# A change to a kernel

A Trainium2 kernel in raw Bass. Each change is traced through the code before it is run; then its result is given, and at the end why.

## The inputs

From the reference program:

~~~python
kernel_name = 'mk_decoder_preln_d1_seqx_r8_e000d5'
~~~

The reference program's inputs, by name, type and shape:

~~~text
x: float32 [8, 128, 256]
ctx_1024: float32 [8, 128, 128]
fside_BxSx2_0: float32 [8, 128, 2]
L0_attn_Wq: float32 [2048, 256]
L0_attn_Wk: float32 [2048, 256]
L0_attn_Wv: float32 [2048, 256]
L0_attn_Wg: float32 [2048, 256]
L0_attn_Wo: float32 [256, 2048]
L0_attn_Ws1: float32 [16, 256]
L0_attn_Ws2: float32 [1024, 16]
L0_attn_bs2: float32 [1024]
L0_attn_g_norm_weight: float32 [128]
L0_xattn_Wq: float32 [256, 256]
L0_xattn_Wkv: float32 [128, 512]
L0_xattn_Wout: float32 [256, 256]
L0_xattn_bout: float32 [256]
L0_ffn_gate_w: float32 [8, 256]
L0_ffn_w1: float32 [8, 128, 256]
L0_ffn_w2: float32 [8, 256, 128]
L0_ffn_w3: float32 [8, 128, 256]
L0_ffn_sw1: float32 [128, 256]
L0_ffn_sw2: float32 [256, 128]
L0_ffn_sw3: float32 [128, 256]
~~~

## The kernel

This version passes the check below. Parts that the changes do not touch are left out, as marked.

~~~python
from contextlib import ExitStack
import numpy as np
import concourse.bass as bass
from concourse import mybir
F32 = mybir.dt.float32
F32R = mybir.dt.float32r
ALU = mybir.AluOpType
ACT = mybir.ActivationFunctionType
AX = mybir.AxisListType
P = 128
SEQS, TOK, DIM = 8, 128, 256
KC = DIM // P
ALL = SEQS * TOK
HALF = ALL // 2
EPS = 1e-5
HEADS, DK, SLOTS = 16, 128, 64
# ... lines 17 to 20 left out
QUAD = 32
C_TRI, C_TRIS, C_ID, C_COS, C_SIN, C_ONE, C_FREQ, C_BEFORE = 0, 128, 256, 384, 512, 640, 641, 645
C_ALL = C_BEFORE + 64
def constants():
# ... lines 25 to 34 left out
    c[[S_RANK, QUAD + S_RANK], C_ONE] = 1.0
# ... lines 36 to 43 left out
PLACE = {f: n for n, f in enumerate(FILLS)}
# ... lines 45 to 73 left out
    for step, n in order:
        if step in ("QKHI", "QKLO") and not split_qk or step in ("VGHI", "VGLO") and not split_vg:
            continue
        if (project if step in PROJECTING else attend):
# ... lines 78 to 84 left out
def split_product(pe, out, w_hi, w_lo, m_hi, m_lo, first=True, last=True):
    pe.matmul(out, w_hi, m_hi, start=first, stop=False)
    pe.matmul(out, w_hi, m_lo, start=False, stop=False)
    return pe.matmul(out, w_lo, m_hi, start=False, stop=last)
def bank(ps, a, b, k):
    return ps[:, a:b].rearrange("p (k c) -> p k c", k=k)
class Norm:
    def __init__(self, nc, ctx, banks, xs, hn, ht_hi, ht_lo, ident, name):
        sb = lambda n, s: ctx.enter_context(nc.sbuf_tensor(f"{name}_{n}", s, F32))
        sem = lambda n: ctx.enter_context(nc.semaphore(f"{name}_{n}"))
        self.banks, self.xs, self.hn, self.ht_hi, self.ht_lo, self.ident = banks, xs, hn, ht_hi, ht_lo, ident
        self.stats, self.mv = sb("stats", [P, SEQS, 6]), sb("mv", [P, SEQS, 2])
        self.var_eps, self.rstd, self.minus_half = sb("var_eps", [P, SEQS]), sb("rstd", [P, SEQS]), sb("minus_half", [P, SEQS])
        self.stats_done, self.mv_done, self.var_done = sem("stats_done"), sem("mv_done"), sem("var_done")
        self.half_set, self.rstd_done, self.hn_done = sem("half_set"), sem("rstd_done"), sem("hn_done")
        self.turned, self.hi_done, self.lo_done = sem("turned"), sem("hi_done"), sem("lo_done")
    def vector_norm(self, dve, x_in=None):
# ... lines 102 to 109 left out
        dve.tensor_scalar(self.var_eps[:, :], self.mv[:, :, 1], EPS, None, ALU.add).then_inc(self.var_done, 1)
        dve.wait_ge(self.rstd_done, 1)
        for b in range(SEQS):
            dve.tensor_scalar(self.hn[:, b, :], self.xs[:, b, :], self.mv[:, b, 0:1], self.rstd[:, b:b + 1],
                              ALU.subtract, ALU.mult).then_inc(self.hn_done, 1)
    def pool(self, pool):
        pool.memset(self.minus_half[:, :], -0.5).then_inc(self.half_set, 1)
        pool.wait_ge(self.half_set, 1)
        pool.wait_ge(self.var_done, 1)
        pool.tensor_tensor(self.rstd[:, :], self.var_eps[:, :], self.minus_half[:, :], ALU.pow).then_inc(self.rstd_done, 1)
    def tensor(self, pe):
        for half in range(2):
            pe.wait_ge(self.hn_done, 4 * half + 4)
            for kc in range(KC):
                for b in range(4):
                    mm = pe.transpose(self.banks[2 * half + kc][:, b * TOK:(b + 1) * TOK],
                                      self.hn[:, 4 * half + b, kc * P:(kc + 1) * P], self.ident)
                mm.then_inc(self.turned, 1)
    def scalar(self, act):
        for n in range(4):
            half, kc = n // 2, n % 2
            act.wait_ge(self.turned, n + 1)
            act.activation(self.ht_hi[:, kc, half * HALF:(half + 1) * HALF], self.banks[n][:, :], ACT.Copy).then_inc(self.hi_done, 1)
    def vector_low(self, dve):
        for n in range(4):
            half, kc = n // 2, n % 2
            cols = slice(half * HALF, (half + 1) * HALF)
# ... lines 137 to 139 left out
def slot_attention(nc, banks, xs, hn, ht_hi, ht_lo, con, x_in, a):
    tri, tris = con[:, C_TRI:C_TRI + TOK], con[:, C_TRIS:C_TRIS + TOK]
    ident, cos, sin = con[:, C_ID:C_ID + P], con[:, C_COS:C_COS + TOK], con[:, C_SIN:C_SIN + TOK]
    with ExitStack() as ctx:
        def sb(name, shape, dt=F32):
            return ctx.enter_context(nc.sbuf_tensor("sa_" + name, shape, dt))
        def sem(name):
            return ctx.enter_context(nc.semaphore("sa_" + name))
# ... lines 148 to 156 left out
        qt, kt = sb("qt", [P, 2, ALL]), sb("kt", [P, 2, ALL])
# ... lines 158 to 164 left out
        top, total, eps_t2 = sb("top", [P, 2, 4]), sb("total", [P, 4, 4]), sb("eps_t2", [P, 4, 4])
        ss, msq, rms = sb("ss", [P, 2, 4]), sb("msq", [P, 2, 4]), sb("rms", [P, 2, 4])
        minus_half = sb("minus_half", [P, 4])
        norm = Norm(nc, ctx, banks, xs, hn, ht_hi, ht_lo, ident, "norm1")
        con_in, ws1_in, ws2_in, gnorm_in, wo_in = sem("con_in"), sem("ws1_in"), sem("ws2_in"), sem("gnorm_in"), sem("wo_in")
        qk_in, vg_in = sem("qk_in"), sem("vg_in")
        ws1_hi_done, ws1_lo_done, ws2_hi_done, ws2_done = sem("ws1_hi_done"), sem("ws1_lo_done"), sem("ws2_hi_done"), sem("ws2_done")
        qk_hi_done, qk_lo_done, vg_hi_done, vg_lo_done = sem("qk_hi_done"), sem("qk_lo_done"), sem("vg_hi_done"), sem("vg_lo_done")
        u_ready, u_full_done, u_hi_done, us_done = sem("u_ready"), sem("u_full_done"), sem("u_hi_done"), sem("us_done")
        wo_scaled, zeros_set, half_set, pair_done = sem("wo_scaled"), sem("zeros_set"), sem("half_set"), sem("pair_done")
        fill, drain, summed = sem("fill"), sem("drain"), sem("summed")
        rope_parts, roped, v_done, th_done = sem("rope_parts"), sem("roped"), sem("v_done"), sem("th_done")
        es_t_done, es_done, log_done, enz_done = sem("es_t_done"), sem("es_done"), sem("log_done"), sem("enz_done")
        a_ready, e_ready, t_ready, w_ready = sem("a_ready"), sem("e_ready"), sem("t_ready"), sem("w_ready")
        o_ready, ot_ready, y_ready = sem("o_ready"), sem("ot_ready"), sem("y_ready")
        masked, scaled, topped, shifted = sem("masked"), sem("scaled"), sem("topped"), sem("shifted")
        totalled, eps_done, w2_done, msq_done = sem("totalled"), sem("eps_done"), sem("w2_done"), sem("msq_done")
        og_done, added = sem("og_done"), sem("added")
        exp_done, qet_done, squared, ogt_done = sem("exp_done"), sem("qet_done"), sem("squared"), sem("ogt_done")
        qe_done, rms_done = sem("qe_done"), sem("rms_done")
# ... lines 185 to 209 left out
        def _(pe):
            for s in (a_ready, e_ready, t_ready, w_ready, o_ready, ot_ready, y_ready):
                pe.sem_inc(s, LEAD)
# ... lines 213 to 217 left out
            for half in range(2):
                cols = slice(half * HALF, (half + 1) * HALF)
                for kc in range(KC):
                    mm = split_product(pe, banks[4 + half][:, :], ws1_hi[:, kc, :], ws1_lo[:, kc, :],
                                       ht_hi[:, kc, cols], ht_lo[:, kc, cols], kc == 0, kc == KC - 1)
                mm.then_inc(u_ready, 1)
            def run(i, attend, project, split_qk, split_vg):
                r = i + 1
                for step, n in turns(PE_ORDER, i, attend, project, split_qk, split_vg):
                    g = n
                    if step in PROJECTING:
                        place = PLACE[step, n]
                        ps = fills[place % 2]
# ... lines 231 to 234 left out
                    if step == "A":
# ... lines 236 to 238 left out
                        for u in range(4):
                            b, h = 2 * g + u // 2, u % 2
                            mm = pe.matmul(ps_a[:, u * TOK:(u + 1) * TOK], kt[:, h, b * TOK:(b + 1) * TOK],
                                           qt[:, h, b * TOK:(b + 1) * TOK], start=True, stop=True)
# ... lines 243 to 299 left out
                    elif step == "QK":
# ... lines 301 to 303 left out
                        cols, w = slice(c * HALF, (c + 1) * HALF), slice(j * DK, (j + 1) * DK)
                        for kc in range(KC):
                            mm = split_product(pe, ps[:, :], qk_hi[:, kc, w], qk_lo[:, kc, w],
                                               ht_hi[:, kc, cols], ht_lo[:, kc, cols], kc == 0, kc == KC - 1)
                        mm.then_inc(fill, 1)
                    elif step == "VG":
                        if n == 0:
                            pe.wait_ge(vg_lo_done, r + 1)
                        cols = slice(n * TOK, (n + 1) * TOK)
                        for kc in range(KC):
                            mm = split_product(pe, ps[:, :], ht_hi[:, kc, cols], ht_lo[:, kc, cols],
                                               vg_hi[:, kc, :], vg_lo[:, kc, :], kc == 0, kc == KC - 1)
                        mm.then_inc(fill, 1)
                    elif step == "ST":
                        pe.wait_ge(pair_done, r + 1)
                        pe.matmul(ps[:, :], ws2_pair[:, :], us[:, n * HALF:(n + 1) * HALF],
                                  start=True, stop=True).then_inc(fill, 1)
                    elif step == "SN":
                        for b in range(4):
                            mm = pe.matmul(ps[:, b * P:(b + 1) * P], us[:, (4 * n + b) * TOK:(4 * n + b + 1) * TOK],
                                           ws2_pair[:, :], start=True, stop=True)
                        mm.then_inc(fill, 1)
                    elif step == "CS":
                        pe.wait_ge(es_done, 2 * r + n + 1)
                        pe.matmul(ps[:, :], tri, es[:, 4 * n:4 * n + 4, :].rearrange("p b m -> p (b m)"),
# ... lines 329 to 333 left out
        def _(dve):
            for s in (masked, scaled, topped, shifted, totalled, eps_done, w2_done, msq_done, og_done, added):
                dve.sem_inc(s, LEAD)
# ... lines 337 to 343 left out
            for q in (1, 3):
                rows = slice(q * QUAD, (q + 1) * QUAD)
                dve.tensor_tensor(ws2[rows, :, :], ws2_raw[rows, :, :], ws2[rows, :, :].bitcast(F32), ALU.subtract).then_inc(ws2_done, 1)
            for half in range(2):
                cols = slice(half * HALF, (half + 1) * HALF)
                dve.wait_ge(u_ready, half + 1)
                dve.wait_ge(con_in, 16)
                dve.tensor_scalar(u_full[:, cols], banks[4 + half][:, :], con[:, C_ONE:C_ONE + 1], None, ALU.add).then_inc(u_full_done, 1)
                dve.wait_ge(u_full_done, half + 1)
                dve.tensor_copy(us[:, cols], u_full[:, cols]).then_inc(us_done, 1)
                dve.wait_ge(us_done, 2 * half + 1)
# ... lines 355 to 358 left out
            def run(i, attend, project, split_qk, split_vg):
                r = i + 1
                for step, n in turns(DVE_ORDER, i, attend, project, split_qk, split_vg):
                    g, s = n, n % 2
                    if step in PROJECTING:
                        ps = fills[PLACE[step, n] % 2]
                        dve.wait_ge(fill, filled(r, (step, n)))
                    if step == "A":
                        dve.wait_ge(a_ready, at(i, g))
                        dve.wait_ge(e_ready, at(i, g - 2))
                        dve.tensor_tensor(att[:, s, :, :], bank(ps_a, 0, 512, 4),
                                          tris.unsqueeze(1).to_broadcast([P, 4, TOK]), ALU.mult).then_inc(masked, 1)
                    elif step == "E":
# ... lines 372 to 374 left out
                        dve.tensor_tensor(okb[:, s, :, :], bank(ps_e, 0, 256, 4),
                                          enz[:, 2 * g:2 * g + 2, :].rearrange("p b (h m) -> p (b h) m", h=2), ALU.mult).then_inc(scaled, 1)
                        dve.wait_ge(scaled, at(i, g))
                        dve.tensor_reduce(top[:, s, :], okb[:, s, :, :], AX.X, ALU.max).then_inc(topped, 1)
                        dve.wait_ge(topped, at(i, g))
                        dve.tensor_tensor(okb[:, s, :, :], okb[:, s, :, :],
                                          top[:, s, :].unsqueeze(2).to_broadcast([P, 4, SLOTS]), ALU.subtract).then_inc(shifted, 1)
                    elif step == "SUM":
                        dve.wait_ge(exp_done, at(i, g))
                        dve.tensor_reduce(total[:, g, :], ex[:, s, :, :], AX.X, ALU.add).then_inc(totalled, 1)
# ... lines 385 to 388 left out
                    elif step == "W":
                        dve.wait_ge(w_ready, at(i, g))
                        dve.wait_ge(o_ready, at(i, g - 2))
                        dve.tensor_tensor(w2t[:, s, :, :], bank(ps_w, 0, 512, 4),
# ... lines 393 to 399 left out
                    elif step == "O":
# ... lines 401 to 403 left out
                        for u in range(4):
                            b, h = 2 * g + u // 2, u % 2
                            ins = dve.scalar_tensor_tensor(out=og[:, s, u, :], in0=ps_o[s][:, u * DK:(u + 1) * DK],
                                                           scalar=rms[:, s, u:u + 1], in1=gate[:, b, h * DK:(h + 1) * DK],
                                                           op0=ALU.mult, op1=ALU.mult)
                        ins.then_inc(og_done, 1)
                    elif step == "Y":
                        dve.wait_ge(y_ready, at(i, g))
                        dve.wait_ge(added, at(i, g - 1))
                        dve.tensor_tensor(xs[:, 2 * g:2 * g + 2, :], bank(ps_y, 0, 512, 2), xs[:, 2 * g:2 * g + 2, :],
                                          ALU.add).then_inc(added, 1)
                    elif step == "QK":
# ... lines 416 to 419 left out
                        psv = bank(ps, 0, 512, 4)
# ... lines 421 to 424 left out
                    elif step == "VG":
# ... lines 426 to 428 left out
                        dve.scalar_tensor_tensor(out=gate[:, n, :], in0=th[:, s, :], scalar=1.0, in1=ps[:, 256:512],
                                                 op0=ALU.add, op1=ALU.mult).then_inc(drain, 1)
                    elif step in ("ST", "SN"):
                        dst, done = (st, es_t_done) if step == "ST" else (sn, es_done)
                        if attend:
                            dve.wait_ge(done, 2 * r + n - 1)
                        dve.tensor_scalar(dst[:, n, :], ps[:, :], -CLAMP, CLAMP, ALU.max, ALU.min).then_inc(drain, 1)
            every_turn(dve, run)
        @block.scalar
        def _(act):
            for s in (exp_done, qet_done, squared, ogt_done):
                act.sem_inc(s, LEAD)
            act.wait_ge(ws1_in, 16)
            act.activation(ws1_hi[:, :, :], ws1_raw[:, :, :], ACT.Copy).then_inc(ws1_hi_done, 1)
            act.wait_ge(qk_in, 16)
            act.activation(qk_hi[:, :, :], qk_raw[:, :, :], ACT.Copy).then_inc(qk_hi_done, 1)
            norm.scalar(act)
            act.wait_ge(ws2_in, 16)
            act.activation(ws2[:, :, :], ws2_raw[:, :, :], ACT.Copy).then_inc(ws2_hi_done, 1)
            act.wait_ge(vg_in, 16)
            act.activation(vg_hi[:, :, :], vg_raw[:, :, :], ACT.Copy).then_inc(vg_hi_done, 1)
            act.wait_ge(ws2_done, 2)
            def run(i, attend, project, split_qk, split_vg):
                r = i + 1
                for step, n in turns(ACT_ORDER, i, attend, project, split_qk, split_vg):
# ... lines 454 to 456 left out
                    if step in ("VG", "CS"):
                        ps = fills[PLACE[step, n] % 2]
                        act.wait_ge(fill, filled(r, (step, n)))
                    if step == "W2P":
                        if attend:
                            act.wait_ge(fill, filled(i, ("SN", 1)))
                        act.activation(ws2_pair[:, :], ws2[:, r, :].bitcast(F32), ACT.Copy).then_inc(pair_done, 1)
                    elif step == "VGHI":
                        act.wait_ge(vg_in, 16 * r + 16)
                        act.wait_ge(fill, filled(i, ("VG", 7)))
                        act.activation(vg_hi[:, :, :], vg_raw[:, :, :], ACT.Copy).then_inc(vg_hi_done, 1)
                    elif step == "QKHI":
                        act.wait_ge(qk_in, 16 * r + 32)
                        act.wait_ge(fill, filled(r, ("QK", 7)))
                        act.activation(qk_hi[:, :, :], qk_raw[:, :, :], ACT.Copy).then_inc(qk_hi_done, 1)
# ... lines 472 to 476 left out
                    elif step == "T":
                        act.wait_ge(t_ready, at(i, g))
                        act.wait_ge(w_ready, at(i, g - 2))
                        act.activation(qet[:, s, :, :], bank(ps_t, 0, 256, 2), ACT.Copy).then_inc(qet_done, 1)
                    elif step == "O":
# ... lines 482 to 484 left out
                        for u in range(4):
                            ins = act.activation(junk[:, u, :], ps_o[s][:, u * DK:(u + 1) * DK], ACT.Square,
                                                 accum_out=ss[:, s, u:u + 1])
                        ins.then_inc(squared, 1)
                    elif step == "OT":
                        act.wait_ge(ot_ready, at(i, g))
                        act.wait_ge(y_ready, at(i, g - 2))
                        act.activation(ogt[:, s, :, :], bank(ps_t, 0, 512, 4), ACT.Copy).then_inc(ogt_done, 1)
                    elif step == "VG":
                        if attend:
                            act.wait_ge(o_ready, at(i, n // 2))
                        act.activation(v[:, n, :], ps[:, 0:256], ACT.Copy).then_inc(v_done, 1)
# ... lines 497 to 499 left out
                        act.activation(th[:, s, :], ps[:, 256:512], ACT.Tanh, scale=0.5).then_inc(th_done, 1)
                    elif step == "ST":
# ... lines 502 to 504 left out
                        cols = slice(n * HALF, (n + 1) * HALF)
# ... lines 506 to 515 left out
                    elif step == "CS":
                        if attend:
                            act.wait_ge(enz_done, 2 * r + n - 1)
                        act.activation(log_cs[:, n, :], ps[:, :], ACT.Ln).then_inc(summed, 1)
# ... lines 520 to 527 left out
        def _(pool):
            for s in (qe_done, rms_done):
                pool.sem_inc(s, LEAD)
            pool.memset(minus_half[:, :], -0.5).then_inc(half_set, 1)
            pool.wait_ge(half_set, 1)
# ... lines 533 to 537 left out
            def run(i, attend, project, split_qk, split_vg):
                r = i + 1
                for step, n in turns(POOL_ORDER, i, attend, project, split_qk, split_vg):
                    g, s = n, n % 2
                    if step == "QK":
                        c, h, dst = n // 4, n % 4 // 2, (qt, kt)[n % 2]
# ... lines 544 to 546 left out
                        pool.tensor_tensor(dst[:, h, c * HALF:(c + 1) * HALF], rope_cos[:, s, :], rope_sin[:, s, :],
# ... lines 548 to 554 left out
                    elif step == "MS":
                        pool.wait_ge(msq_done, at(i, g))
                        pool.wait_ge(og_done, at(i, g - 2))
                        pool.tensor_tensor(rms[:, s, :], msq[:, s, :], minus_half[:, :], ALU.pow).then_inc(rms_done, 1)
                    elif step == "VGLO":
                        pool.wait_ge(vg_hi_done, r + 1)
                        pool.tensor_tensor(vg_lo[:, :, :], vg_raw[:, :, :], vg_hi[:, :, :].bitcast(F32), ALU.subtract).then_inc(vg_lo_done, 1)
                    elif step == "QKLO":
                        pool.wait_ge(qk_hi_done, r + 2)
                        pool.tensor_tensor(qk_lo[:, :, :], qk_raw[:, :, :], qk_hi[:, :, :].bitcast(F32), ALU.subtract).then_inc(qk_lo_done, 1)
            every_turn(pool, run)
XHEADS, XDIM, CTX = 32, 8, 128
STACK = 32
XV = XDIM + 1
HG = XHEADS // 4
LEAD_B = 2
TWO_PI = 2 * np.pi
# ... lines 572 to 587 stand in the diff
    return k * (b + LEAD_B) + n + 1
def sequences(engine, run):
    run(-1, 1, False, True)
    with engine.Fori(0, SEQS - 2, 2) as b:
        run(b, 0, True, True)
        run(b + 1, 1, True, True)
    run(SEQS - 2, 0, True, True)
    run(SEQS - 1, 1, True, False)
def cross_attention(nc, banks, xs, con, w, a):
    ident = con[:, C_ID:C_ID + P]
    with ExitStack() as ctx:
        def sb(name, shape, dt=F32):
            return ctx.enter_context(nc.sbuf_tensor("xa_" + name, shape, dt))
        def sem(name):
            return ctx.enter_context(nc.semaphore("xa_" + name))
        wq, wkv, wout = sb("wq", [P, KC, DIM]), sb("wkv", [P, 2 * DIM]), sb("wout", [P, KC, DIM])
        bout, ctx_all, pos = sb("bout", [P, DIM]), sb("ctx_all", [P, SEQS, TOK]), sb("pos", [P, SEQS, 2])
        angle, turns_, trig = sb("angle", [P, 2, SEQS, 4]), sb("turns", [P, 2, SEQS, 4]), sb("trig", [P, 2, SEQS, 4])
        cos, sin = sb("cos", [P, SEQS, 4, 2]), sb("sin", [P, SEQS, 4, 2])
        stats, mv, var_eps = sb("stats", [P, SEQS, 6]), sb("mv", [P, SEQS, 2]), sb("var_eps", [P, SEQS])
        rstd, minus_half = sb("rstd", [P, SEQS, 1]), sb("minus_half", [P, SEQS])
# ... lines 609 to 615 stand in the diff
        rsum, att, att_t = sb("rsum", [P, XHEADS]), sb("att", [P, DIM]), sb("att_t", [P, KC, TOK])
        par_in, ctx_in, wq_in, pos_in = sem("par_in"), sem("ctx_in"), sem("wq_in"), sem("pos_in")
        wout_in, bout_in = sem("wout_in"), sem("bout_in")
        table, trig_done, tables_done, set_done = sem("table"), sem("trig_done"), sem("tables_done"), sem("set_done")
        stats_done, mv_done, var_done, rstd_done = sem("stats_done"), sem("mv_done"), sem("var_done"), sem("rstd_done")
        dve_sems = [sem(n) for n in ("h2_done", "neg_done", "rsum_done", "att_done", "added")]
        h2_done, neg_done, rsum_done, att_done, added = dve_sems
        g_dve, top_done = sem("g_dve"), sem("top_done")
        pe_g, pe_l1, pe_l2, pe_av, pe_at, pe_out = [sem(n) for n in ("pe_g", "pe_l1", "pe_l2", "pe_av", "pe_at", "pe_out")]
        g_act, exp_done, v_done, hi_done, att_t_done = [sem(n) for n in ("g_act", "exp_done", "v_done", "hi_done", "att_t_done")]
        ctx_done, rot_done, lo_done, bias_done = [sem(n) for n in ("ctx_done", "rot_done", "lo_done", "bias_done")]
        ps_g, ps_1, ps_2, ps_av, ps_m = banks[0:2], banks[2:4], banks[4:6], banks[6], banks[7]
        block = ctx.enter_context(nc.Block())
        @block.sync
        def _(sp):
            sp.dma_start(pos[:, :, :], a["pos"].rearrange("b t p -> t b p")).then_inc(pos_in, 16)
            sp.dma_start(wkv[:, :], a["wkv"]).then_inc(par_in, 16)
            sp.dma_start(ctx_all[:, :, :], a["ctx_t"].rearrange("b c t -> c b t")).then_inc(ctx_in, 16)
            sp.dma_start(wq[:, :, :], a["xwq"]).then_inc(wq_in, 16)
            sp.dma_start(wout[:, :, :], a["wout"]).then_inc(wout_in, 16)
            sp.dma_start(bout[:, :], a["bout"].to_broadcast([P, DIM])).then_inc(bout_in, 16)
            sp.dma_start(w["w13_raw"][:, :, :, :], a["w13"]).then_inc(w["w13_in"], 16)
            sp.dma_start(w["gate_raw"][:, :, :], a["gate"]).then_inc(w["gate_in"], 16)
            sp.dma_start(w["w2"][:, :, :], a["w2"]).then_inc(w["w2_in"], 16)
        @block.tensor
        def _(pe):
            for s, k in ((pe_g, NG), (pe_l1, 8), (pe_l2, 8), (pe_av, 8), (pe_at, 1), (pe_out, 1)):
                pe.sem_inc(s, k * LEAD_B)
            def run(turn, s, second, first):
                for step, n in X_PE:
                    if not (second if step in SECOND else first):
                        continue
                    b = turn if step in SECOND else turn + 1
# ... lines 649 to 660 stand in the diff
                                pe.wait_ge(par_in, 16)
                            mm = pe.matmul(ps[:, :], ctx_b[:, :], wkv[:, :], start=True, stop=True)
                        elif n == GT_H:
                            pe.wait_ge(h2_done, done(b))
                            for kc in range(KC):
                                mm = pe.transpose(ps[:, kc * TOK:(kc + 1) * TOK], h2[:, kc * P:(kc + 1) * P], ident)
                        elif n == GT_Q:
                            pe.wait_ge(g_act, done(b, G_ACT[GT_H], len(G_ACT)))
                            if not second:
                                pe.wait_ge(wq_in, 16)
                            for kc in range(KC):
                                mm = pe.matmul(ps[:, 0:DIM], h2t[:, kc, :], wq[:, kc, :], start=(kc == 0), stop=(kc == KC - 1))
                        else:
                            which, half = (0, n - GT_K) if n < GT_QT else (1, (n - GT_QT) % 2)
                            if n < GT_QM:
                                pe.wait_ge(lo_done, done(b, which, 2))
                            else:
                                pe.wait_ge(neg_done, done(b))
                            for j in range(4):
                                hg = 4 * half + j
                                mm = pe.transpose(ps[:, j * TOK:(j + 1) * TOK],
# ... lines 682 to 715 stand in the diff
                        pe.wait_ge(att_done, done(b))
                        pe.wait_ge(added, done(b - 1))
                        for kc in range(KC):
                            mm = pe.transpose(ps_m[:, kc * TOK:(kc + 1) * TOK], att[:, kc * P:(kc + 1) * P], ident)
                        mm.then_inc(pe_at, 1)
                    elif step == "OUT":
                        pe.wait_ge(att_t_done, done(b))
# ... lines 723 to 736 stand in the diff
            for b in range(SEQS):
                dve.wait_ge(stats_done, b + 1)
                dve.bn_aggr(out=mv[:, b, :], in_=stats[:, b, :]).then_inc(mv_done, 1)
            dve.wait_ge(mv_done, SEQS)
            dve.tensor_scalar(var_eps[:, :], mv[:, :, 1], EPS, None, ALU.add).then_inc(var_done, 1)
            freq = con[:, C_FREQ:C_FREQ + 4].rearrange("p (a f) -> p a f", a=2)
            dve.wait_ge(pos_in, 16)
            for c in range(SEQS):
                dve.tensor_tensor(angle[:, 0, c, :].rearrange("p (a f) -> p a f", a=2), pos[:, c, :].unsqueeze(2).to_broadcast([P, 2, 2]),
                                  freq, ALU.mult).then_inc(table, 1)
            n = SEQS
            dve.wait_ge(table, n)
            dve.tensor_scalar(angle[:, 1, :, :], angle[:, 0, :, :], np.pi / 2, None, ALU.add).then_inc(table, 1)
# ... lines 750 to 752 left out
            dve.tensor_scalar(turns_[:, :, :, :], turns_[:, :, :, :], ROUNDER, None, ALU.subtract).then_inc(table, 1)
            dve.wait_ge(table, n + 3)
            dve.scalar_tensor_tensor(out=angle[:, :, :, :], in0=turns_[:, :, :, :], scalar=-TWO_PI_HI, in1=angle[:, :, :, :],
                                     op0=ALU.mult, op1=ALU.add).then_inc(table, 1)
            dve.wait_ge(table, n + 4)
            dve.scalar_tensor_tensor(out=angle[:, :, :, :], in0=turns_[:, :, :, :], scalar=-(TWO_PI - TWO_PI_HI), in1=angle[:, :, :, :],
                                     op0=ALU.mult, op1=ALU.add).then_inc(table, 1)
            dve.wait_ge(table, n + 5)
            dve.tensor_scalar(angle[:, :, :, :], angle[:, :, :, :], -3.1415925, 3.1415925, ALU.max, ALU.min).then_inc(table, 1)
            dve.wait_ge(trig_done, 1)
            for c in range(2):
                dve.tensor_copy(cos[:, :, :, c], trig[:, 1, :, :]).then_inc(tables_done, 1)
# ... lines 765 to 778 stand in the diff
                        dve.wait_ge(pe_g, done(b, n, NG))
                        if n == GT_KV:
                            dve.wait_ge(v_done, done(b))
                        dve.wait_ge(rot_done, done(b - 1, which, 2))
                        cos_b = cos[:, b, :, :].rearrange("p f c -> p (f c)").unsqueeze(1).to_broadcast([P, XHEADS, XDIM])
                        pairs = ps.rearrange("p h (f c) -> p h f c", c=2)
                        out2 = by_sin[:, which, :, :].rearrange("p h (f c) -> p h f c", c=2)
                        dve.tensor_tensor(by_cos[:, which, :, :], ps, cos_b, ALU.mult)
                        for c in range(2):
                            sin_b = sin[:, b, :, c].unsqueeze(1).to_broadcast([P, XHEADS, 4])
# ... lines 789 to 797 stand in the diff
                                          ALU.mult).then_inc(neg_done, 1)
                    elif step == "AT":
                        av = ps_av[:, 0:XHEADS * XV].rearrange("p (h c) -> p h c", c=XV)
                        dve.wait_ge(pe_av, done(b, 7, 8))
                        dve.reciprocal(rsum[:, :], av[:, :, XDIM]).then_inc(rsum_done, 1)
                        dve.wait_ge(rsum_done, done(b))
                        dve.wait_ge(pe_at, done(b - 1))
                        dve.tensor_tensor(att[:, :].rearrange("p (h c) -> p h c", c=XDIM), av[:, :, 0:XDIM],
                                          rsum[:, :].unsqueeze(2).to_broadcast([P, XHEADS, XDIM]), ALU.mult).then_inc(att_done, 1)
                    elif step == "OUT":
                        dve.wait_ge(pe_out, done(b))
                        dve.wait_ge(bias_done, done(b))
# ... lines 810 to 812 left out
        def _(act):
            act.sem_inc(g_act, len(G_ACT) * LEAD_B)
            act.sem_inc(exp_done, 8 * LEAD_B)
            act.sem_inc(v_done, LEAD_B)
            act.sem_inc(hi_done, 2 * LEAD_B)
            act.sem_inc(att_t_done, LEAD_B)
            act.wait_ge(table, SEQS + 6)
            act.activation(trig[:, :, :, :], angle[:, :, :, :], ACT.Sin).then_inc(trig_done, 1)
            def run(turn, s, second, first):
                for step, n in X_ACT:
                    if not (second if step in SECOND else first):
                        continue
                    b = turn if step in SECOND else turn + 1
                    p = s if step in SECOND else 1 - s
                    if step == "L2":
                        act.wait_ge(pe_l2, done(b, n, 8))
                        act.wait_ge(pe_av, done(b, n - 2, 8) if n >= 2 else done(b - 1, n + 6, 8))
                        act.activation(wt[:, n % 2, :, :], bank(ps_2[n % 2], 0, 512, 4), ACT.Exp, scale=XDIM ** -0.5).then_inc(exp_done, 1)
                    elif step == "G" and n == GT_KV:
                        act.wait_ge(pe_g, done(b, n, NG))
                        act.wait_ge(pe_av, done(b - 2, 7, 8))
                        act.activation(va[:, p, :, 0:XDIM], ps_g[0][:, DIM:2 * DIM].rearrange("p (h c) -> p h c", c=XDIM),
                                       ACT.Copy).then_inc(v_done, 1)
                    elif step == "G" and n == GT_H:
                        act.wait_ge(pe_g, done(b, n, NG))
# ... lines 838 to 850 stand in the diff
                        for at_ in ((0, 1), (0, 2))[n]:
                            ins = act.activation(stack[:, n, :, at_ * XDIM:(at_ + 1) * XDIM].bitcast(F32R), rot[:, n, :, :], ACT.Copy)
                        ins.then_inc(hi_done, 1)
                    elif step == "AT":
# ... lines 855 to 861 stand in the diff
            for s, k in ((ctx_done, 1), (rot_done, 2), (lo_done, 2), (bias_done, 1)):
                pool.sem_inc(s, k * LEAD_B)
            pool.memset(minus_half[:, :], -0.5).then_inc(set_done, 1)
# ... lines 865 to 871 stand in the diff
            pool.wait_ge(bout_in, 16)
            def run(turn, s, second, first):
                b = turn + 1
                for step, n in X_POOL:
                    if not first:
                        continue
                    if step == "CTX":
# ... lines 879 to 885 stand in the diff
                        pool.wait_ge(hi_done, done(b, n, 2))
                        lo = (2, 1)[n]
                        pool.tensor_tensor(stack[:, n, :, lo * XDIM:(lo + 1) * XDIM].bitcast(F32R), rot[:, n, :, :],
                                           stack[:, n, :, 0:XDIM], ALU.subtract).then_inc(lo_done, 1)
                    elif step == "BIAS":
                        pool.wait_ge(h2_done, done(b))
                        pool.tensor_tensor(xs[:, b, :], xs[:, b, :], bout[:, :], ALU.add).then_inc(bias_done, 1)
            sequences(pool, run)
EXPERTS, HID, TOPK = 8, 128, 2
NE = EXPERTS + 1
def feed_forward(nc, banks, xs, hn, ht_hi, ht_lo, con, w, a, out):
    ident = con[:, C_ID:C_ID + P]
    with ExitStack() as ctx:
        def sb(name, shape, dt=F32):
            return ctx.enter_context(nc.sbuf_tensor("ff_" + name, shape, dt))
        def sem(name):
            return ctx.enter_context(nc.semaphore("ff_" + name))
# ... lines 903 to 907 left out
        ones_set, routed, exp_done, step_done, scale_done = [sem(n) for n in ("ones_set", "routed", "exp_done", "step_done", "scale_done")]
        up, silu_done, hid_done, turned, hid_t_done, down, added, stored = [
            sem(n) for n in ("up", "silu_done", "hid_done", "turned", "hid_t_done", "down", "added", "stored")]
        w_hi_done, w_lo_done, gate_hi_done, gate_lo_done = [sem(n) for n in ("w_hi_done", "w_lo_done", "gate_hi_done", "gate_lo_done")]
# ... lines 912 to 922 left out
        def _(pe):
# ... lines 924 to 926 left out
            for b in range(SEQS):
                cols = slice(b * TOK, (b + 1) * TOK)
# ... lines 929 to 972 left out
        def _(dve):
# ... lines 974 to 987 left out
            def link(ins, n):
                ins.then_inc(step_done, 1)
# ... lines 990 to 993 left out
            before = con[:, C_BEFORE:C_BEFORE + 64]
            for b in range(SEQS):
# ... lines 996 to 998 left out
                ins = dve.tensor_tensor(same[:, b, :, :], other, own, ALU.is_equal)
            link(ins, 3)
            link(dve.tensor_tensor(same[:, :, :, :].rearrange("p b e f -> p b (e f)"), same[:, :, :, :].rearrange("p b e f -> p b (e f)"),
                                   before.unsqueeze(1).to_broadcast([P, SEQS, 64]), ALU.mult), 4)
            link(dve.tensor_tensor(above[:, :, :, :], above[:, :, :, :], same[:, :, :, :], ALU.add), 5)
            link(dve.tensor_reduce(rank[:, :, :], above[:, :, :, :], AX.X, ALU.add), 6)
# ... lines 1005 to 1013 left out
            for c in range(4):
                dve.wait_ge(down, tile(NE - 1, 2 * c + 1))
                dve.tensor_tensor(xs[:, 2 * c:2 * c + 2, :], bank(ps_y[c], 0, 512, 2), xs[:, 2 * c:2 * c + 2, :], ALU.add).then_inc(added, 1)
        @block.scalar
        def _(act):
            act.wait_ge(w["gate_in"], 16)
            act.wait_ge(w["w13_in"], 16)
            act.activation(w["gate_hi"][:, :, :], w["gate_raw"][:, :, :], ACT.Copy).then_inc(gate_hi_done, 1)
            for e in range(NE):
                act.activation(w["w13_hi"][:, :, e, :], w["w13_raw"][:, :, e, :], ACT.Copy).then_inc(w_hi_done, 1)
# ... lines 1024 to 1032 left out
            def keep(t, b):
# ... lines 1034 to 1036 left out
                act.activation(hid_t[:, b % 2, :], ps_t[b % 2][:, 0:TOK], ACT.Copy).then_inc(hid_t_done, 1)
# ... lines 1038 to 1055 left out
def decoder_layer(nc, a, out):
    with ExitStack() as ctx:
        def sb(name, shape, dt=F32):
            return ctx.enter_context(nc.sbuf_tensor(name, shape, dt))
        banks = [ctx.enter_context(nc.psum_tensor(f"bank{n}", [P, 512], F32)) for n in range(8)]
# ... lines 1061 to 1075 left out
def layouts(i):
    def rows(m):
        return m.reshape(KC, P, -1).transpose(1, 0, 2)
    def heads(m):
        return rows(m).reshape(P, KC, PAIRS, 2, DK).transpose(2, 0, 1, 3, 4)
# ... lines 1081 to 1083 left out
    for n in range(4):
        ws1[:, :, QUAD * n:QUAD * n + S_RANK] = rows(i["L0_attn_Ws1"].T)
        ws2[QUAD * n:QUAD * n + S_RANK] = i["L0_attn_Ws2"].T.reshape(S_RANK, PAIRS, P)
        ws2[QUAD * n + S_RANK] = i["L0_attn_bs2"].reshape(PAIRS, P)
# ... lines 1088 to 1090 left out
    return {
# ... lines 1092 to 1101 left out
        "xwq": rows(i["L0_xattn_Wq"]),
        "wkv": i["L0_xattn_Wkv"],
        "wout": rows(i["L0_xattn_Wout"]),
        "bout": i["L0_xattn_bout"].reshape(1, DIM),
        "gate": rows(i["L0_ffn_gate_w"].T),
# ... lines 1107 to 1121 left out
~~~

## The check

Each version is built for the chip and then run in the instruction-level simulator with its race detector on. The run must end, and the outputs must be finite and agree with the reference within bounds. A version can fail by a data race, a semaphore race, a deadlock, NaN or inf, wrong values, a read of memory that it has not written, or a refusal by the build. The simulator fills memory that was never written with NaN and refuses most reads of bytes that still belong to an earlier tile.

## Change 1, to the kernel above

~~~diff
--- before.py
+++ after.py
@@ -572,16 +572,16 @@
 TWO_PI_HI = 6.28125
 ROUNDER = 1.5 * 2 ** 23
 GT_KV, GT_H, GT_Q, GT_K, GT_QT, GT_QM, NG = 0, 1, 2, 3, 5, 7, 9
-G_ACT = {GT_H: 0, 3: 1, 4: 2, 5: 3, 6: 4, 7: 5, 8: 6}
-G_DVE = {GT_KV: 0, GT_Q: 1}
-X_PE = [("L2", 0), ("L2", 1), ("G", 0), ("AV", 0), ("L2", 2), ("AV", 1), ("G", 1), ("L2", 3), ("AV", 2), ("G", 2),
-        ("L2", 4), ("G", 3), ("G", 4), ("AV", 3), ("L2", 5), ("AV", 4), ("G", 5), ("G", 6), ("L2", 6), ("AV", 5),
-        ("L1", 0), ("L1", 1), ("L2", 7), ("AV", 6), ("L1", 2), ("L1", 3), ("AV", 7), ("L1", 4), ("L1", 5), ("L1", 6), ("L1", 7),
-        ("AT", 0), ("OUT", 0), ("G", 7), ("G", 8)]
-X_DVE = [("G", 0), ("H", 0), ("G", 2), ("L1", 0), ("L1", 1), ("L1", 2), ("L1", 3), ("AT", 0),
-         ("L1", 4), ("L1", 5), ("L1", 6), ("L1", 7), ("NEG", 0), ("OUT", 0)]
-X_ACT = [("L2", 0), ("L2", 1), ("G", 0), ("L2", 2), ("G", 1), ("HI", 0), ("L2", 3), ("L2", 4), ("G", 3), ("G", 4), ("HI", 1),
-         ("L2", 5), ("G", 5), ("G", 6), ("L2", 6), ("L2", 7), ("AT", 0), ("G", 7), ("G", 8)]
+G_ACT = {GT_H: 0, 3: 1, 5: 2, 6: 3, 7: 4}
+G_DVE = {GT_KV: 0, GT_Q: 1, 4: 2, 8: 3}
+X_PE = [("L2", 0), ("L2", 1), ("G", 0), ("AV", 0), ("L2", 2), ("G", 1), ("AV", 1), ("L2", 3), ("G", 2), ("AV", 2),
+        ("L2", 4), ("G", 3), ("G", 4), ("AV", 3), ("L2", 5), ("G", 5), ("G", 6), ("AV", 4), ("L2", 6), ("L1", 0), ("L1", 1),
+        ("AV", 5), ("L2", 7), ("L1", 2), ("L1", 3), ("AV", 6), ("L1", 4), ("L1", 5), ("L1", 6), ("L1", 7), ("AV", 7),
+        ("G", 7), ("G", 8), ("AT", 0), ("OUT", 0)]
+X_DVE = [("G", 0), ("H", 0), ("G", 2), ("G", 4), ("L1", 0), ("L1", 1), ("L1", 2), ("L1", 3), ("L1", 4), ("L1", 5),
+         ("L1", 6), ("L1", 7), ("NEG", 0), ("AT", 0), ("G", 8), ("OUT", 0)]
+X_ACT = [("L2", 0), ("L2", 1), ("G", 0), ("HI", 0), ("L2", 2), ("G", 1), ("L2", 3), ("L2", 4), ("HI", 1), ("G", 3),
+         ("L2", 5), ("G", 5), ("G", 6), ("L2", 6), ("L2", 7), ("G", 7), ("AT", 0)]
 X_POOL = [("CTX", 0), ("ROT", 0), ("LO", 0), ("ROT", 1), ("LO", 1), ("BIAS", 0)]
 SECOND = {"L2", "AV", "AT", "OUT"}
 def done(b, n=0, k=1):
@@ -609,7 +609,8 @@
         h2, h2t, ctx_b = sb("h2", [P, DIM]), sb("h2t", [P, KC, TOK]), sb("ctx_b", [P, TOK])
         by_cos, by_sin, rot = sb("by_cos", [P, 2, XHEADS, XDIM]), sb("by_sin", [P, 2, XHEADS, XDIM]), sb("rot", [P, 2, XHEADS, XDIM])
         stack = sb("stack", [P, 2, XHEADS, STACK])
-        kt, qt = sb("kt", [P, 2, HG, TOK], F32R), sb("qt", [P, 2, HG, TOK], F32R)
+        kt, qt = sb("kt", [P, 2, HG, TOK], F32R), sb("qt", [P, HG, TOK], F32R)
+        k_diag, q_diag = sb("k_diag", [P, HG, 4, TOK], F32R), sb("q_diag", [P, HG, 4, TOK], F32R)
         va = sb("va", [P, 2, XHEADS, XV])
         top = sb("top", [P, HG, 4])
         wt = sb("wt", [P, 2, 4, TOK])
@@ -649,12 +650,12 @@
                     p = s if step in SECOND else 1 - s
                     if step == "G":
                         ps = ps_g[n % 2]
-                        before = n - 2 if n >= 2 else n % 2 + (8 if n == 0 else 6)
+                        before = n - 2 if n >= 2 else (8, 7)[n]
                         last = b if n >= 2 else b - 1
                         if before in G_ACT:
                             pe.wait_ge(g_act, done(last, G_ACT[before], len(G_ACT)))
                         else:
-                            pe.wait_ge(g_dve, done(last, G_DVE[before], 2))
+                            pe.wait_ge(g_dve, done(last, G_DVE[before], len(G_DVE)))
                         if n == GT_KV:
                             pe.wait_ge(ctx_done, done(b))
                             if not second:
@@ -682,34 +683,27 @@
                                                   stack[:, which, 4 * hg:4 * hg + 4, :].rearrange("p h c -> p (h c)"), ident)
                         mm.then_inc(pe_g, 1)
                     elif step == "L1":
-                        hl, half = n // 2, n % 2
                         if n == 0:
                             pe.wait_ge(g_act, done(b, G_ACT[6], len(G_ACT)))
+                        if n == 4:
+                            pe.wait_ge(g_dve, done(b, G_DVE[4], len(G_DVE)))
                         pe.wait_ge(top_done, done(b, n - 2, 8) if n >= 2 else done(b - 1, n + 6, 8))
-                        rows = slice(hl * QUAD, hl * QUAD + 3 * XDIM)
-                        for j in range(4):
-                            hg = 4 * half + j
-                            mm = pe.matmul(ps_1[n % 2][:, j * TOK:(j + 1) * TOK], qt[rows, p, hg, :], kt[rows, p, hg, :],
-                                           start=True, stop=True)
-                        mm.then_inc(pe_l1, 1)
+                        pe.matmul(ps_1[n % 2][:, :], qt[:, n, :], k_diag[:, n, :, :].rearrange("p h t -> p (h t)"),
+                                  start=True, stop=True).then_inc(pe_l1, 1)
                     elif step == "L2":
-                        hl, half = n // 2, n % 2
                         if n == 0:
-                            pe.wait_ge(g_act, done(b, G_ACT[8], len(G_ACT)))
+                            pe.wait_ge(g_act, done(b, G_ACT[7], len(G_ACT)))
+                        if n == 4:
+                            pe.wait_ge(g_dve, done(b, G_DVE[8], len(G_DVE)))
                         pe.wait_ge(exp_done, done(b, n - 2, 8) if n >= 2 else done(b - 1, n + 6, 8))
-                        rows = slice(hl * QUAD, hl * QUAD + 3 * XDIM + 1)
-                        for j in range(4):
-                            hg = 4 * half + j
-                            mm = pe.matmul(ps_2[n % 2][:, j * TOK:(j + 1) * TOK], kt[rows, p, hg, :], qt[rows, p, hg, :],
-                                           start=True, stop=True)
-                        mm.then_inc(pe_l2, 1)
+                        pe.matmul(ps_2[n % 2][:, :], kt[:, p, n, :], q_diag[:, n, :, :].rearrange("p h t -> p (h t)"),
+                                  start=True, stop=True).then_inc(pe_l2, 1)
                     elif step == "AV":
-                        hl, half = n // 2, n % 2
                         pe.wait_ge(exp_done, done(b, n, 8))
                         if n == 0:
                             pe.wait_ge(att_done, done(b - 1))
                         for j in range(4):
-                            h = 4 * (4 * half + j) + hl
+                            h = 4 * n + j
                             mm = pe.matmul(ps_av[:, h * XV:(h + 1) * XV], wt[:, n % 2, j, :], va[:, p, h, :], start=True, stop=True)
                         mm.then_inc(pe_av, 1)
                     elif step == "AT":
@@ -723,14 +717,14 @@
                         for kc in range(KC):
                             mm = pe.matmul(ps_m[:, 0:DIM], att_t[:, kc, :], wout[:, kc, :], start=(kc == 0), stop=(kc == KC - 1))
                         mm.then_inc(pe_out, 1)
-            pe.wait_ge(set_done, 4)
+            pe.wait_ge(set_done, 6)
             pe.wait_ge(wout_in, 16)
             sequences(pe, run)
         @block.vector
         def _(dve):
             for s in dve_sems:
                 dve.sem_inc(s, LEAD_B)
-            dve.sem_inc(g_dve, 2 * LEAD_B)
+            dve.sem_inc(g_dve, len(G_DVE) * LEAD_B)
             dve.sem_inc(top_done, 8 * LEAD_B)
             for b in range(SEQS):
                 dve.bn_stats(out=stats[:, b, :], in_=xs[:, b, :]).then_inc(stats_done, 1)
@@ -765,14 +759,30 @@
                 dve.tensor_scalar(sin[:, :, :, c], trig[:, 0, :, :], 2.0 * c - 1.0, None, ALU.mult).then_inc(tables_done, 1)
             dve.wait_ge(tables_done, 4)
             dve.wait_ge(rstd_done, 1)
+            dve.wait_ge(set_done, 6)
             def run(turn, s, second, first):
                 for step, n in X_DVE:
                     if not (second if step in SECOND else first):
                         continue
                     b = turn if step in SECOND else turn + 1
+                    p = s if step in SECOND else 1 - s
                     if step == "H":
                         dve.wait_ge(pe_g, done(b - 1, GT_H, NG))
                         dve.tensor_scalar(h2[:, :], xs[:, b, :], mv[:, b, 0:1], rstd[:, b, 0:1], ALU.subtract, ALU.mult).then_inc(h2_done, 1)
+                    elif step == "G" and n in (4, 8):
+                        dve.wait_ge(pe_g, done(b, n, NG))
+                        ps = bank(ps_g[0], 0, 512, 4)
+                        if n == 4:
+                            dve.wait_ge(pe_l2, done(b - 2, 7, 8))
+                            dve.wait_ge(pe_l1, done(b - 1, 7, 8))
+                            dve.tensor_copy(kt[:, p, 4:8, :], ps)
+                        else:
+                            dve.wait_ge(pe_l2, done(b - 1, 7, 8))
+                        dst, rows = (k_diag, 3 * XDIM) if n == 4 else (q_diag, 3 * XDIM + 1)
+                        for hl in range(4):
+                            part = slice(hl * QUAD, hl * QUAD + rows)
+                            ins = dve.tensor_copy(dst[part, 4:8, hl, :], ps[part])
+                        ins.then_inc(g_dve, 1)
                     elif step == "G":
                         which = G_DVE[n]
                         ps = ps_g[n % 2][:, 0:DIM].rearrange("p (h c) -> p h c", c=XDIM)
@@ -789,9 +799,8 @@
                             ins = dve.tensor_tensor(out2[:, :, :, c], pairs[:, :, :, 1 - c], sin_b, ALU.mult)
                         ins.then_inc(g_dve, 1)
                     elif step == "L1":
-                        hl, half = n // 2, n % 2
                         dve.wait_ge(pe_l1, done(b, n, 8))
-                        dve.tensor_reduce(top[:, 4 * half:4 * half + 4, hl], bank(ps_1[n % 2], 0, 512, 4), AX.X, ALU.max).then_inc(top_done, 1)
+                        dve.tensor_reduce(top[:, n, :], bank(ps_1[n % 2], 0, 512, 4), AX.X, ALU.max).then_inc(top_done, 1)
                     elif step == "NEG":
                         dve.wait_ge(top_done, done(b, 7, 8))
                         dve.tensor_scalar(stack[:, 1, :, 3 * XDIM].bitcast(F32R), top[:, :, :].rearrange("p g h -> p (g h)"), -1.0, None,
@@ -838,13 +847,23 @@
                         act.wait_ge(pe_g, done(b - 1, GT_Q, NG))
                         act.activation(h2t[:, :, :], bank(ps_g[1], 0, DIM, KC), ACT.Copy).then_inc(g_act, 1)
                     elif step == "G":
-                        dst, half = (kt, n - GT_K) if n < GT_QT else (qt, (n - GT_QT) % 2)
                         act.wait_ge(pe_g, done(b, n, NG))
-                        if n < GT_QM:
-                            act.wait_ge(pe_l2, done(b - 2, 7, 8))
+                        ps = bank(ps_g[n % 2], 0, 512, 4)
+                        if n in (5, 6):
+                            act.wait_ge(pe_l1, done(b - 1, 7, 8))
+                            ins = act.activation(qt[:, 4 * (n - 5):4 * (n - 4), :], ps, ACT.Copy)
                         else:
-                            act.wait_ge(pe_l1, done(b, 7, 8))
-                        act.activation(dst[:, p, 4 * half:4 * half + 4, :], bank(ps_g[n % 2], 0, 512, 4), ACT.Copy).then_inc(g_act, 1)
+                            if n == 3:
+                                act.wait_ge(pe_l2, done(b - 2, 7, 8))
+                                act.wait_ge(pe_l1, done(b - 1, 7, 8))
+                                act.activation(kt[:, p, 0:4, :], ps, ACT.Copy)
+                            else:
+                                act.wait_ge(pe_l2, done(b - 1, 7, 8))
+                            dst, rows = (k_diag, 3 * XDIM) if n == 3 else (q_diag, 3 * XDIM + 1)
+                            for hl in range(4):
+                                part = slice(hl * QUAD, hl * QUAD + rows)
+                                ins = act.activation(dst[part, 0:4, hl, :], ps[part], ACT.Copy)
+                        ins.then_inc(g_act, 1)
                     elif step == "HI":
                         act.wait_ge(rot_done, done(b, n, 2))
                         act.wait_ge(pe_g, done(b - 1, (4, 8)[n], NG))
@@ -855,7 +874,7 @@
                         act.wait_ge(pe_at, done(b))
                         act.wait_ge(pe_out, done(b - 1))
                         act.activation(att_t[:, :, :], bank(ps_m, 0, DIM, KC), ACT.Copy).then_inc(att_t_done, 1)
-            act.wait_ge(set_done, 4)
+            act.wait_ge(set_done, 6)
             sequences(act, run)
         @block.gpsimd
         def _(pool):
@@ -865,7 +884,8 @@
             pool.memset(va[:, :, :, :], 1.0).then_inc(set_done, 1)
             pool.memset(stack[:, 1, :, 3 * XDIM:], 0.0).then_inc(set_done, 1)
             pool.memset(stack[:, 0, :, 3 * XDIM:], 1.0).then_inc(set_done, 1)
-            pool.wait_ge(set_done, 4)
+            pool.memset(k_diag[:, :, :, :].bitcast(F32), 0.0).then_inc(set_done, 1)
+            pool.memset(q_diag[:, :, :, :].bitcast(F32), 0.0).then_inc(set_done, 1)
             pool.wait_ge(var_done, 1)
             pool.tensor_tensor(rstd[:, :, 0], var_eps[:, :], minus_half[:, :], ALU.pow).then_inc(rstd_done, 1)
             pool.wait_ge(ctx_in, 16)
@@ -879,7 +899,7 @@
                         pool.wait_ge(pe_g, done(b - 1, GT_KV, NG))
                         pool.tensor_copy(ctx_b[:, :], ctx_all[:, b, :]).then_inc(ctx_done, 1)
                     elif step == "ROT":
-                        pool.wait_ge(g_dve, done(b, n, 2))
+                        pool.wait_ge(g_dve, done(b, n, len(G_DVE)))
                         pool.wait_ge(lo_done, done(b - 1, n, 2))
                         pool.tensor_tensor(rot[:, n, :, :], by_cos[:, n, :, :], by_sin[:, n, :, :], ALU.add).then_inc(rot_done, 1)
                     elif step == "LO":
~~~

### Trace

1. Hunks in order.
- Tables: `G_ACT` becomes {1:0, 3:1, 5:2, 6:3, 7:4} (5 per turn) and `G_DVE` {0:0, 2:1, 4:2, 8:3} (4 per turn). `X_PE`, `X_DVE` and `X_ACT` are reordered.
- Buffers: `qt` loses its double buffer. `k_diag` and `q_diag` [P, 8, 4, 128] F32R are new.
- PE "G": `before` for n = 0, 1 is (8, 7), and the count is len(G_DVE).
- PE L1/L2: one 512-column matmul each, with new n == 4 waits. AV uses head 4n+j.
- PE waits `set_done` 6. The `g_dve` lead is 4*2.
- DVE: waits `set_done` 6, takes G4 and G8, and reduces to `top[:, n, :]`.
- ACT: G3 writes `kt` and `k_diag`, G5/G6 write `qt`, G7 writes `q_diag`. It waits `set_done` 6.
- Pool: loses `pool.wait_ge(set_done, 4)` and gains two memsets. ROT waits with len(G_DVE).

2. Counts. `done(b,n,k)` = k(b+2)+n+1.
- ACT issues G1, G3, G5, G6, G7 in that order, matching indices 0..4. DVE issues G0, G2, G4, G8, matching 0..3. PE issues G0..G8 in order, so `pe_g` indices hold.
- At b = 0, PE G0 waits g_dve done(-1,3,4) = 8, equal to the lead 8. PE G1 waits g_act done(-1,4,5) = 10, equal to the lead 10.
- ROT n = 1 at b = 0 waits 4*2+2 = 10, which is G2's increment.

3. Reuse of `ps_g`. Bank 0 serves 0,2,4,6,8 and bank 1 serves 1,3,5,7.
- G2 waits on G0's DVE read, which itself waited on `v_done`, so ACT's V read is covered.
- G4 waits DVE index 1, G6 DVE index 2, G8 ACT index 3. G3, G5 and G7 wait ACT indices 0, 1 and 2. G0 and G1 of the next sequence wait G8 and G7. Each names the actual reader.

4. Is the arithmetic the same? The transpose puts head hl of group n at rows 32hl..32hl+31.
- L1 contracts 128 rows of `qt[:, n, :]` with `k_diag`, which has 24 live rows per block and memset zeros elsewhere. Row 24 of `qt` may hold an old -top, but it is finite and meets zero.
- L2 uses 25 rows: `kt` row 24 is the 1.0 from the stack memset, and `q_diag` row 24 is -top.
- `top[:, n, :]` flattened by (g h) gives head 4n+hl, and AV's `h = 4 * n + j` agrees with `wt[:, n % 2, j, :]`.

5. Legality. Partition starts are 0, 32, 64, 96 with 24 or 25 rows, source and destination alike. Each output is 512 fp32 columns, one bank. DVE and ACT may read PSUM. The memsets go through F32 views into SBUF. Growth is 32-4 = 28 KiB per partition; the full total cannot be formed from the printed lines.

6. Overwrites.
- `k_diag` at b: G3 and G4 both wait `pe_l1` done(b-1,7,8). `qt` at G5/G6 waits the same. `q_diag` at G7 and G8 waits `pe_l2` done(b-1,7,8). `kt[:, p]` waits `pe_l2` done(b-2,7,8), and only L2 reads it now.
- The old G7/G8 wait on this sequence's L1 guarded the shared `qt`. G7/G8 no longer write `qt`, so its removal is harmless.

7. Writers before readers. L1 0..3 needs `k_diag` 0:4 (G3) and `qt` 0:4 (G5), and `g_act` index 3 covers both. L1 4 adds g_dve index 2 for G4. L2 0 waits G7, L2 4 waits G8. DVE, ACT and PE all wait `set_done` 6, and the Pool makes exactly six increments: `minus_half`, `va`, two `stack`, two diag.

8. Can the new order deadlock? Take turn 0 with second b = 0 and first b = 1.
- PE issues L2 0, L2 1, G0, AV0, L2 2, G1. ACT gives exp 0 and 1, then V, then waits in HI 0 for ROT 0. ROT 0 needs DVE G0, which needs V, already issued. H follows and frees PE G1.
- ACT HI 1 waits ROT 1, hence DVE G2 and PE G2. PE G2 needs only ACT G1 and DVE G0, both earlier. PE G3 needs LO 0, which has HI 0. G5 needs ACT G3 and LO 1. G6 needs DVE G4, which needs PE G4.
- L2 7 on PE needs exp 5. L1 2..7 need DVE reductions. AV7 needs exp 7, which ACT issues before G7. PE G7 needs NEG, which DVE issues before AT. G8 needs ACT G6. PE AT then needs DVE AT, already past AV7. DVE G8 precedes DVE OUT.
- The prologue run(-1) uses only leads: `pe_l2` done(-1,7,8) = 16 against 16. The last turn has no first steps. No cycle appears.

9. Removed Pool wait. What did `pool.wait_ge(set_done, 4)` protect? The Pool writes `pool.memset(minus_half[:, :], -0.5).then_inc(set_done, 1)` and later reads it in `pool.tensor_tensor(rstd[:, :, 0], var_eps[:, :], minus_half[:, :], ALU.pow)`. After the change only `pool.wait_ge(var_done, 1)` stands between. `var_done` comes from DVE after bn_stats, bn_aggr and `mv_done`. In the printed lines DVE first waits on `set_done` only after `rstd_done`, so `var_done` carries no knowledge of the memset. The PE and ACT waits at 6 do not reach the Pool before this read.

10. Does Pool program order suffice? The Trainium skill's GPSIMD reference says completion gates only what waits on the instruction's semaphore and does not hold back the next Pool instruction; its measured stale case is a read of another core's partitions. Here each core reads its own partitions, and five memsets sit between, two of 4096 elements per partition, so stale values on silicon look unlikely. An ordering checker still has no semaphore edge for this write and read.
The kernel waits on its own engine for just this elsewhere: `pool.wait_ge(half_set, 1)` directly after the other `minus_half` memsets, and ROT's wait on the Pool's own `lo_done`. No printed pair shows a same-engine dependency left bare. The suspicion stays open as an unordered write then read.

11. Did the removed wait cover other Pool accesses? LO writes stack columns 0..23, disjoint from the 24: memsets. `va` is later touched by ACT and PE, both behind `set_done` 6. Only `minus_half` is exposed.

12. Other same-engine hazards. `top` is rewritten by L1 of b+1 after NEG of b: PE G7 of b waited on `neg_done`, and `pe_l1` of b+1 follows it. NEG overwrites column 24 after transposes 5 and 6, through `g_act` index 3 and `pe_l1`. Both are ordered.

13. Weighing. The block-diagonal rewrite, its counts and its order hold. The one fault found is the lost wait between the `minus_half` memset and the Pool pow. It exists on every schedule and comes before the first sequence. The values would probably be right, so the race detector is what should report it. The remaining doubt is whether that detector accepts Pool program order. The forecast is a data race on `minus_half`.

Verdict before the run: it fails with a data race (chance of passing: 14 in 100).

### Result

The version failed with a data race.

~~~text
RaceCondition: Single-core race (core 0)
READ(xa_minus_half) without proper synchronization with prior op WRITE(xa_minus_half) which is Pool instruction #153, but this READ is only synchronized with Pool instructions through #152.
Prior Instruction I-4208 :  PL Memset out=[dt.float32@xa_minus_half_set:[[8, 128], [1, 8]]] mode=Const constant=3204448256  update:S[xa_set_done]++1
Current Instruction I-4215 :  PL TensorTensor wait:S[xa_var_done]>=1 out=[dt.float32@xa_rstd_set:[[8, 128], [1, 8]]] in=[dt.float32@xa_var_eps_set:[[8, 128], [1, 8]], dt.float32@xa_minus_half_set:[[8, 128], [1, 8]]] op=AluOpType.pow  update:S[xa_rstd_done]++1
~~~

## Trying a fix

Step 9 already found it. The message's prior write, I-4208 (Pool instruction #153), is the `minus_half` memset; its read, I-4215, waits only for `xa_var_done`>=1 and is synchronized through #152. The deleted `pool.wait_ge(set_done, 4)` was that edge; waiting for 6 now covers every memset.

~~~diff
--- before.py
+++ after.py
@@ -887,4 +887,5 @@
             pool.memset(k_diag[:, :, :, :].bitcast(F32), 0.0).then_inc(set_done, 1)
             pool.memset(q_diag[:, :, :, :].bitcast(F32), 0.0).then_inc(set_done, 1)
+            pool.wait_ge(set_done, 6)
             pool.wait_ge(var_done, 1)
             pool.tensor_tensor(rstd[:, :, 0], var_eps[:, :], minus_half[:, :], ALU.pow).then_inc(rstd_done, 1)
~~~

Six Pool memsets each add 1 to `set_done`, so the wait is met only when all have completed, `minus_half` included, and the pow reads ordered data. All six precede the wait and need no other engine, so no deadlock or uncounted increment arises. The total matches the PE, ACT and DVE waits. The run stopped at setup, so a later fault in the new order could still show; the traced counts and reuse waits make that unlikely. Chance of passing: 88 in 100.

The patched version passed the check.

The run confirms that the restored wait closes the reported race and that no second fault follows in the simulator; the patched version was not run on a chip. The patch cures the fault by giving the read a real completion wait. Waiting for 6 also holds the pow behind five memsets that it does not read. The block-diagonal rewrite is kept whole.

## Why change 1 failed

The deciding rule comes from the message: the checker grants no ordering from Pool program order, so a Pool read of a Pool write needs a semaphore path or an explicit drain. Before the change `pool.wait_ge(set_done, 4)` supplied that path, after four memsets.

On a chip harm is unlikely (not run). Both operands start at partition 0, so each Q7 core reads what it wrote itself, and five memsets lie between. The Trainium skill's GPSIMD reference describes stale reads where a different core wrote in the preceding instruction.

The trace in hindsight. The forecast was right. Steps 9 and 10 decided it: step 9 found that `var_done` carries no knowledge of the memset, and step 10 found no semaphore edge for the pair. The result settles step 13's doubt, "whether that detector accepts Pool program order": it does not.

Side facts in steps 10 and 11 are false. Step 11 says "LO writes stack columns 0..23"; with `lo = (2, 1)[n]` it writes 16..23 for n = 0 and 8..15 for n = 1, and only reads 0..7. The conclusion, disjoint from the memsets from column 24 on, stands.

Step 10 names ROT's wait on `lo_done` as a wait "for just this", a write and then a read. It guards the other direction: LO reads `rot`, and the next ROT overwrites it. Step 10's "No printed pair shows a same-engine dependency left bare" is false too: the matmuls of `split_product` add into one `out` with no wait between them. The Trainium skill's PSUM page says that matmuls complete in program order, so those pairs settle nothing about the Pool.

To carry over. When a change removes or recounts a wait on a shared setup semaphore, list every write it covered, including the waiting engine's own. On the Pool, a later read of such a write needs another semaphore path or an explicit drain to satisfy this checker, and program order is neither.
